# A change to a kernel

A Trainium2 kernel in raw Bass. Each change is traced through the code before it is run; then its result is given, and at the end why.

## The inputs

From the reference program:

~~~python
kernel_name = 'mk_gnn_resnorm_d4_gnn_r8_a47b42'
~~~

The reference program's inputs, by name, type and shape:

~~~text
x: float32 [6250, 96]
src: int32 [106250]
dst: int32 [106250]
edge_attr_17: float32 [106250, 17]
edge_attr_32: float32 [106250, 32]
L0_gnn_W1_msg: float32 [96, 96]
L0_gnn_W1_edge: float32 [32, 96]
L0_gnn_W1_root: float32 [96, 96]
L0_gnn_b1: float32 [96]
L0_gnn_W2_msg: float32 [96, 96]
L0_gnn_W2_edge: float32 [32, 96]
L0_gnn_W2_root: float32 [96, 96]
L0_gnn_b2: float32 [96]
L1_gnn_W1: float32 [96, 17]
L1_gnn_b1: float32 [96]
L1_gnn_W2: float32 [96, 96]
L1_gnn_b2: float32 [96]
L1_gnn_Ws: float32 [96, 96]
L1_gnn_bs: float32 [96]
L1_gnn_Wn: float32 [96, 96]
L1_gnn_bn: float32 [96]
L3_gnn_weight: float32 [96, 96]
L3_gnn_bias: float32 [96]
~~~

## The kernel

This version passes the check below. Parts that the changes do not touch are left out, as marked.

~~~python
from contextlib import ExitStack
import concourse.bass as bass
from concourse import mybir
F32 = mybir.dt.float32
BF16 = mybir.dt.bfloat16
I32 = mybir.dt.int32
I16 = mybir.dt.int16
ALU = mybir.AluOpType
ACT = mybir.ActivationFunctionType
AX = mybir.AxisListType
N, E, D = 6250, 106250, 96
DE32 = 32
COPIES = (0, 64, 96)
PART_AT = (0, 64, 96)
P = 128
QT = 4
Q = QT * P
CT = 4 * QT
CHUNK = CT * P
PAIRS = -(-E // (2 * CHUNK))
EP = PAIRS * 2 * CHUNK
TILES = EP // P
QUARTERS = 8 * PAIRS
STORES = (PAIRS, PAIRS + 3)
GT = 5
GROUPS = 10
GPAIRS = GROUPS // 2
NT = GT * GROUPS
NP = NT * P
GN = GT * P
GF = GT * D
SPLIT_AT = {2: (1, 0, 0), 3: (1, 0, 1), 4: (1, 0, 2), 6: (1, 1, 0), 7: (1, 1, 1), 0: (0, 1, 2)}
# ... lines 33 to 38 left out
SPARSE = 3
# ... lines 40 to 42 left out
WINDOW, WINDOWS = 8, 16
HALF = WINDOW * WINDOWS // 2
HI = 49
# ... lines 46 to 53 left out
BUILT = 25
# ... lines 55 to 66 stand in the diff
    tables = [nc.dram_tensor(f"table{p}", [NP, D], F32).ap() for p in range(PASSES)]
    rows = nc.dram_tensor("scanned_rows", [EP + 1, D], F32).ap()
    keep_sum_d = nc.dram_tensor("keep_sum_d", [1, EP], BF16).ap()
    keep_max_d = nc.dram_tensor("keep_max_d", [1, EP], BF16).ap()
# ... lines 71 to 74 left out
    ordered_ea = {EDGE32: nc.dram_tensor("ordered_ea32_t", [DE32, EP], F32).ap(),
                  EDGE17: nc.dram_tensor("ordered_ea17_t", [DE32, EP], F32).ap()}
    ordered_src = nc.dram_tensor("ordered_src_t", [P, TILES], I32).ap()
    ordered_dst = nc.dram_tensor("ordered_dst", [1 + EP], I32).ap()
# ... lines 79 to 84 stand in the diff
    out_v = out.rearrange("(t p) f -> p t f", p=P)
    bn_dim = nc.vector.BN_STATS_DIM
    ctx = ExitStack()
    with ctx:
        def sb(name, shape, dt=F32, at=None):
            return (at or ctx).enter_context(nc.sbuf_tensor(name, shape, dt))
        def sem(name, at=None):
            return (at or ctx).enter_context(nc.semaphore(name))
        x_sb = sb("x_sb", [P, NT, D])
        r_sb = sb("r_sb", [P, NT, D])
        agg = sb("agg", [P, 2, GT, D])
        node = sb("node", [P, 2, GT, D])
# ... lines 97 to 108 left out
        ids = sb("ids", [P, 2, TILES], I32)
        part = sb("part", [P, TILES], I32)
        lo = {k: sb(f"lo_{k}", [P, TILES], BF16) for k in ("dst", "src")}
        hi = {k: sb(f"hi_{k}", [P, TILES], BF16) for k in ("dst", "src")}
        flag = sb("flag", [P, TILES])
# ... lines 114 to 120 left out
        roots = sb("roots", [P, 3, NT])
        dis, inn, outn = norms[:, 0, :], norms[:, 1, :], norms[:, 2, :]
        dis2 = sb("dis2", [P, NT])
# ... lines 124 to 131 stand in the diff
        start_at = sb("start_at", [P, NT], I32)
        start_ix = sb("start_ix", [GATHERED, SETS], I32)
        key_ix = sb("key_ix", [GATHERED, SETS, KEY_READS], I32)
        zero_row = sb("zero_row", [1, D])
        falls = sb("falls", [P, 1])
        nearest = sb("nearest", [P, 1])
# ... lines 138 to 140 left out
        W = {}
# ... lines 142 to 147 left out
        with ExitStack() as sparse:
            src_ix = sb("src_ix", [P, 2, CT], I32, sparse)
            gath = sb("gath", [P, 2, CT, D], at=sparse)
            hid = sb("hid", [D + 1, 2, Q], at=sparse)
            scan = sb("scan", [D + 1, 2, CHUNK], at=sparse)
            back = sb("back", [P, 2, CT * D], at=sparse)
            hot_lo = sb("hot_lo", [P, 2, 2, QT, P], BF16, sparse)
            hot_hi = sb("hot_hi", [P, 2, 2, QT, NT], BF16, sparse)
            with ExitStack() as of_general:
# ... lines 157 to 167 left out
                one_lo = sb("one_lo", [P, P], at=of_general)
                one_lo_t = sb("one_lo_t", [P, P], at=of_general)
                one_hi = sb("one_hi", [P, NT], at=of_general)
                place = sb("place", [P, NT], at=of_general)
                rank = sb("rank", [P, 1], at=of_general)
                found = sb("found", [P, 1], at=of_general)
                to = sb("to", [P, 1], I32, of_general)
# ... lines 175 to 181 stand in the diff
                with ExitStack() as at_second:
                    key_got = sb("key_got", [GATHERED, SETS, KEY_READS, ROW_EDGES, 2], at=at_second)
                adj = sb("adj", [P, 2, HALF, HI], BF16, of_fast)
# ... lines 185 to 190 stand in the diff
        banks = ctx.enter_context(nc.psum_tensor("banks", [P, 8, 512], F32))
        back_ps = [banks[:, b, 0:QT * D] for b in (0, 1)]
        w_ps = [banks[:, b, 0:QT * D] for b in (2, 3)]
        turn_ps = [banks[0:D, b, :] for b in (4, 5)]
        hid_ps = [banks[0:D, b, :] for b in (6, 7)]
# ... lines 196 to 200 left out
        node_turn_ps = banks[0:D, 2:4, :].rearrange("p b c -> p (b c)")[:, 0:GN]
# ... lines 202 to 204 left out
        before_ps = banks[:, 2, 0:2 * NT]
        lines_ps = banks[:, 2, 0:2 * P]
# ... lines 207 to 213 stand in the diff
        s_near = sem("s_near")
        of_general = ExitStack()
        s_falls = sem("s_falls")
# ... lines 217 to 240 left out
        s_const = sem("s_const")
# ... lines 242 to 248 left out
        s_ea = [sem(f"s_ea{b}") for b in (0, 1)]
        s_keep = [sem(f"s_keep{b}") for b in (0, 1)]
        s_gath = [sem(f"s_gath{k}") for k in range(8)]
        s_hid_ps = sem("s_hid_ps")
        s_hid = sem("s_hid")
# ... lines 254 to 258 left out
        s_w = sem("s_w")
        s_msg = sem("s_msg")
        s_turn = sem("s_turn")
# ... lines 262 to 264 left out
        s_rows = [sem(f"s_rows{b}") for b in (0, 1)]
# ... lines 266 to 271 stand in the diff
        s_roots = sem("s_roots")
        def in_parts(name, *which):
            return {n: sem(f"{name}_{n}", of_general if n > SPARSE else ctx) for n in which}
        s_end_ix = in_parts("s_end_ix", 1, 2, 3, 4, 5, 6)
        s_agg = {n: [sem(f"s_agg{b}_{n}", of_general if n > SPARSE else ctx) for b in (0, 1)] for n in (1, 2, 3, 4, 5, 6)}
# ... lines 277 to 302 left out
        s_window_out = sem("s_window_out")
# ... lines 304 to 333 left out
        def over_groups(eng, *stages):
            def step(i, b, known):
                for stage, lag in stages:
                    g = 2 * i + b - lag if known else None
                    if not known or 0 <= g < GROUPS:
                        stage(i + (b - lag) // 2, (b - lag) % 2, known and g < 2)
            for s in range(4):
                step(s // 2, s % 2, True)
            with eng.Fori(2, GPAIRS) as i:
                step(i, 0, False)
                step(i, 1, False)
            for s in range(GROUPS, GROUPS + max(lag for _, lag in stages)):
                step(s // 2, s % 2, True)
        def edge_columns(i, k):
            c = DE32 * (2 * (i % 2) + k // 4)
            return ea_of[c:c + DE32, k % 4 * Q:k % 4 * Q + Q], lambda n: w_edge_of[c:c + DE32, n, :]
        def pair_loaded(p, i):
            return PAIRS // 2 * p + i // 2 + 1
        def under(i, k, n):
            return type(i) is int and 8 * i + k < n
# ... lines 354 to 380 left out
        def _(sp):
# ... lines 382 to 412 left out
            with sp.If(is_general > 0):
# ... lines 414 to 440 left out
                for p in range(PASSES):
                    keep_d = keep_max_d if IS_MAX[p] else keep_sum_d
                    def loads_of_pair(i, first, last):
                        for b in (0, 1):
# ... lines 445 to 468 left out
                            sp.dma_start(keep[:, b, :], keep_d[0:1, at].to_broadcast([D, CHUNK])).then_inc(s_keep[b], 16)
# ... lines 470 to 473 left out
            with sp.Else():
                for n, w in enumerate((w_l0_edge1, w_l0_edge2, w_edge_in)):
# ... lines 476 to 483 stand in the diff
                            if KIND[p] == EDGE17:
# ... lines 485 to 497 stand in the diff
                        nodes(p)
                def load_adjacency(n, t, j):
                    place, a = HI * n + 3 * t + j, (n + j) % ABUFS
                    if n > 0 or type(t) is not int or t > 0:
                        sp.wait_ge(d_mm, place - 2)
                        sp.sem_inc(s_passed, 1)
                    sp.dma_start(adj_in[:, a, :, :].rearrange("p c h -> p (c h)"),
                                 adjacency[bass.ds(3 * t + j, 1), :, :, :, :].rearrange("o p a c h -> (o p) (a c h)"))\
# ... lines 506 to 512 stand in the diff
                    with sp.Fori(1, TRIOS) as t:
# ... lines 514 to 519 left out
        def _(pool):
            pool.memset(ident[:, :], 1.0)
# ... lines 522 to 528 stand in the diff
            pool.tensor_copy(iota_key[:, :], first_keys())
            pool.tensor_copy(iota_b[:, :], iota_i[:, :]).then_inc(s_const, 1)
            pool.affine_select(out=ident[:, :], in_=ident[:, :], compare_op=ALU.is_equal, fill=0.0, base=0,
                               pattern=[[-1, P]], channel_multiplier=1).then_inc(s_const, 1)
            pool.affine_select(out=upper[:, :], in_=upper[:, :], compare_op=ALU.is_ge, fill=0.0, base=0,
                               pattern=[[1, P]], channel_multiplier=-1).then_inc(s_const, 1)
            pool.wait_ge(s_order, 1)
            def nodes(p):
                n = p + 1
                for b in (0, 1):
                    pool.wait_ge(s_rows[b], 16 * (STORES[b] * (p + 1) + b))
                def gather_ends(i, b, first):
                    if not first:
                        pool.wait_ge({2: s_nturn, 5: s_node}.get(p, s_agg_used)[n], 2 * i + b - 1)
                    pool.wait_ge(s_end_ix[n], 2 * i + b + 1)
                    pool.sem_inc(s_passed, 1)
                    for t in range(GT):
                        pool.indirect_dma_start(
                            agg[:, b, t, :], None, rows[:, :],
                            bass.IndirectOffsetOnAxis(ap=end_ix[:, b, t:t + 1], axis=0),
                        ).then_inc(s_agg[n][b], 16)
                over_groups(pool, (gather_ends, 0))
# ... lines 551 to 580 left out
            with pool.Else():
                pool.wait_ge(s_ids, 32)
                for p in range(SPARSE):
                    for b in (0, 1):
                        pool.wait_ge(s_table[p][b], 16 * GPAIRS)
                    def gather_pair(i, first, last):
                        for b in (0, 1):
                            for k in range(4):
                                if not first and KIND[p] == EDGE17:
                                    pool.wait_ge(s_msg, 8 * i + 4 * b + k - 7)
                                elif not first:
                                    pool.wait_ge(s_turn, QUARTERS * p + 8 * i + 4 * b + k - 7)
                                for t in range(QT * k, QT * k + QT):
                                    n = CT * (2 * i + b) + t
                                    pool.indirect_dma_start(
                                        gath[:, b, t, :], None, tables[p][:, :],
# ... lines 597 to 603 stand in the diff
                        for g in range(SETS):
# ... lines 605 to 610 left out
        def _(pe):
# ... lines 612 to 630 left out
            def settle():
                pe.wait_ge(s_first_weights, 32)
                pe.wait_ge(s_ones_row, 1)
                for g in range(GROUPS):
# ... lines 635 to 641 stand in the diff
                    pe.wait_ge(s_deg, 1)
                    pe.matmul(prefix_ps[:, 0:NT], upper[:, :], deg[:, :], start=True, stop=True)
# ... lines 644 to 658 stand in the diff
                    pe.wait_ge(s_nt[n], 2 * i + b + 1)
# ... lines 660 to 669 left out
                stages = {0: [(turn_nodes, 0), (multiply_r, 1), (multiply_y, 0)],
# ... lines 671 to 677 stand in the diff
                pe.wait_ge(s_y[0], GROUPS)
                with pe.Fori(0, QUARTERS) as q:
# ... lines 680 to 701 left out
                    def hidden(i, k):
                        b, at = k // 4, k % 4 * Q
                        if at == 0:
                            pe.wait_ge(s_part[2], 2 * i + b + 1)
                        if not under(i, k, 2):
                            pe.wait_ge(s_hid, 8 * i + k - 1)
                        for n in range(3):
                            m = pe.matmul(hid_ps[k % 2], w_parts[n][:, :], parts[:, b, at:at + Q],
                                          start=n == 0, stop=n == 2)
                        m.then_inc(s_hid_ps, 1)
# ... lines 712 to 726 left out
                    def turn(i, k):
                        if KIND[p] == PLAIN:
                            pe.wait_ge(s_gath[k], 16 * QT * (PAIRS * p + i + 1))
                        else:
                            pe.wait_ge(s_msg, base + 8 * i + k + 1)
                        if not under(i, k, 2):
                            pe.wait_ge(s_scan, base + 8 * i + k - 1)
                        for t in range(QT):
                            if KIND[p] == PLAIN:
                                rows_in = gath[:, k // 4, QT * (k % 4) + t, :]
                            else:
                                rows_in = msg[:, k % 2, t * D:(t + 1) * D]
                            m = pe.transpose(turn_ps[k % 2][:, t * P:(t + 1) * P], rows_in, ident[:, :])
                        m.then_inc(s_turn, 1)
# ... lines 741 to 784 left out
            with pe.Else():
                settle()
# ... lines 787 to 831 stand in the diff
                        g8 = (k - LAG) % 8
                        b, g = g8 // 4, g8 % 4
                        pe.wait_ge(s_scan, base + 8 * i + k - LAG + 1)
                        if not (first and k < LAG + 2):
                            pe.wait_ge(s_evac, base + 8 * i + k - LAG - 1)
# ... lines 837 to 840 left out
                    def count(i, k, first, last):
# ... lines 842 to 845 left out
                        for s in (0, 1):
                            for t in range(QT):
                                m = pe.matmul(hists_ps[s], hot_lo[:, h, s, t, :], hot_hi[:, h, s, t, :],
                                              start=first and k == 2 and t == 0, stop=last and k == 1 and t == QT - 1,
                                              skip_group_check=True)
                        m.then_inc(s_hist, 1)
                    def count_windows(i, k):
                        if p == 0:
                            return
                        for j in (0, 1):
                            n = WINDOWS * BUILT * (p - 1) + WINDOWS * i + 2 * k + j
                            pe.wait_ge(s_window_hot, n + 1)
                            if not (p == 1 and under(i, k, 1)):
                                pe.wait_ge(s_window_out, n - 1)
                            for a in range(KEY_TILES):
# ... lines 861 to 866 stand in the diff
                            if c >= 1:
# ... lines 868 to 886 left out
                        turn_keys()
# ... lines 888 to 902 stand in the diff
                                count_windows(i + (k - 1) // 8, (k - 1) % 8)
                            turn(i, k)
# ... lines 905 to 958 left out
        def _(act):
            act.dma_start(part[:, :], dst_now).then_inc(s_seq, 16)
# ... lines 961 to 966 stand in the diff
                   .then_inc(s_y[0], 1)
            act.dma_start(ids[:, 0, :], dst_t).then_inc(s_ids, 16)
            act.dma_start(ids[:, 1, :], src_t).then_inc(s_ids, 16)
# ... lines 970 to 1038 left out
            with act.If(is_general > 0):
# ... lines 1040 to 1048 left out
                for p in range(PASSES):
                    base = QUARTERS * p
                    def hidden_relu(i, k):
                        act.wait_ge(s_hid_ps, 8 * i + k + 1)
                        if not under(i, k, 2):
                            act.wait_ge(s_w, base + 8 * i + k - 1)
                        act.activation(hid[0:D, k % 2, :], hid_ps[k % 2], ACT.Relu, bias=W["edge_in_b"][:, 0:1])\
                           .then_inc(s_hid, 1)
# ... lines 1057 to 1106 left out
                    nodes(p)
            with act.Else():
# ... lines 1109 to 1119 stand in the diff
                        g8 = (k - LAG) % 8
# ... lines 1121 to 1124 left out
                        act.wait_ge(s_back, base + 8 * i + k - LAG + 1)
# ... lines 1126 to 1133 left out
                    def take_windows(i, k):
                        half, tile = k // 4, BUILT * (p - 1) + i
                        for j in (0, 1):
                            n = WINDOWS * tile + 2 * k + j
                            if k % 4 == 0 and j == 0 and not (p == 1 and under(i, 0, 1)):
                                act.wait_ge(s_adj[half], 16 * tile)
                            act.wait_ge(s_window_mm, n + 1)
                            at = WINDOW * ((2 * k + j) % (WINDOWS // 2))
                            act.activation(adj[:, half, at:at + WINDOW, :].rearrange("p d h -> p (d h)"), window_ps[j], ACT.Copy)\
                               .then_inc(s_window_out, 1)
                        if k % 4 == 3:
                            act.wait_ge(s_window_out, WINDOWS * tile + 2 * k + 2)
                            act.dma_start(adjacency[bass.ds(tile, 1), :, half, :, :].rearrange("o p c h -> (o p) (c h)"),
                                          adj[:, half, :, :].rearrange("p c h -> p (c h)")).then_inc(s_adj[half], 16)
# ... lines 1148 to 1157 left out
                    if p == 1:
                        for g in range(SETS):
                            act.wait_ge(s_key_turn, g + 1)
# ... lines 1161 to 1173 stand in the diff
                    all_pairs(pair, leave_lines if p == 0 else None)
                    for k in range(LAG):
                        evacuate(PAIRS, k, False)
                    if p == 0:
# ... lines 1178 to 1180 left out
                        act.dma_start(window_at.rearrange("o (t m) -> (o m) t", m=WINDOWS), start_at[0:P:WINDOW, :],
                                      allow_slow_non_contiguous=True)\
# ... lines 1183 to 1189 left out
                    def stage(i, b, w):
                        act.wait_ge(d_var[n], 2 * i + b + 1)
                        act.activation(dev[:, b, 0:w], mean_var[:, b, 0:w, 1], ACT.Sqrt, bias=eps[:, 0:1]).then_inc(d_dev[n], 1)
# ... lines 1193 to 1215 left out
                def leave_turned(i, b, w):
# ... lines 1217 to 1220 left out
                    act.activation(node_t[0:D, b, 0:w * P], dense_turn_ps[:, 0:w * P], ACT.Copy).then_inc(d_nt, 1)
                over_units(act, 4, (deviation(1), 0), (normalise_x, 0))
                over_units(act, 4, (deviation(2), 1), (normalise_y, 1), (leave_turned, 0))
# ... lines 1224 to 1229 stand in the diff
            ve.memset(node_t[D:D + 1, :, :], 1.0).then_inc(s_const, 1)
            ve.wait_ge(s_seq, 32)
# ... lines 1232 to 1244 stand in the diff
            ve.tensor_scalar(general[:, :], falls_ps, 0.5, None, ALU.is_gt).then_inc(s_order, 1)
# ... lines 1246 to 1298 left out
            def nodes(p, dense=False):
# ... lines 1300 to 1370 left out
                def factors(i, b, first):
# ... lines 1372 to 1374 left out
                    ve.scalar_tensor_tensor(shift[:, b, :], mean_var[:, b, :, 0], -1.0, rstd[:, b, :],
                                            ALU.mult, ALU.mult).then_inc(s_rstd[n], 1)
                def parts_zero(i, b, first):
                    ve.wait_ge(s_y[n], 2 * i + b + 1)
                    into_parts(bass.ds((2 * i + b) * GT, GT), GT, 0).then_inc(d_r[0], 1)
# ... lines 1380 to 1386 stand in the diff
                                  4: [(hop, 0), (factors, 0)],
                                  5: [(scale_in, 0), (dense_sum, 1), (factors, 1)]}[p])
            is_general = ve.value_load(general[0:1, 0:1], min_val=0, max_val=1)
            with ve.If(is_general > 0):
# ... lines 1391 to 1398 left out
                ve.tensor_scalar(lower[:, :], upper[:, :], -1.0, 1.0, ALU.mult, ALU.add).then_inc(o_hist_all, 1)
# ... lines 1400 to 1403 left out
                with ve.Fori(0, TILES) as t:
# ... lines 1405 to 1411 stand in the diff
                    ve.tensor_copy(dst_f[:, :], ids[:, 0, bass.ds(t, 1)])
# ... lines 1413 to 1431 left out
                for p in range(PASSES):
                    base = QUARTERS * p
                    keep_op, take_op = (ALU.min, ALU.max) if IS_MAX[p] else (ALU.mult, ALU.add)
                    def message(i, k):
                        ve.wait_ge(s_w, base + 8 * i + k + 1)
                        ve.wait_ge(s_gath[k], 16 * QT * (PAIRS * p + i + 1))
                        if not under(i, k, 2):
                            ve.wait_ge(s_turn, base + 8 * i + k - 1)
                        ve.tensor_tensor(msg[:, k % 2, :], w_ps[k % 2],
                                         gath[:, k // 4, QT * (k % 4):QT * (k % 4) + QT, :].rearrange("p t f -> p (t f)"),
                                         ALU.add if KIND[p] == EDGE32 else ALU.mult).then_inc(s_msg, 1)
# ... lines 1443 to 1518 left out
                    elif p == 3:
                        ve.wait_ge(s_hist, 2 * QUARTERS)
# ... lines 1521 to 1523 left out
                        ve.drain()
# ... lines 1525 to 1544 stand in the diff
                            ve.wait_ge(s_keep[i % 2], 16 * pair_loaded(p, i))
                        if at == 0:
                            if not first:
                                ve.wait_ge(s_back, base + 8 * i + k - 4)
# ... lines 1549 to 1561 left out
                    def window_hots(i, k):
                        for j in (0, 1):
                            n = WINDOWS * BUILT * (p - 1) + WINDOWS * i + 2 * k + j
                            h = 2 * (k % 2) + j
                            if not (p == 1 and under(i, k, 2)):
                                ve.wait_ge(s_window_mm, n - 3)
# ... lines 1568 to 1574 stand in the diff
                        ve.scalar_tensor_tensor(flag[:, :], ids[:, 0, :], float(KEY_HI), hi["src"][:, :], ALU.mult, ALU.add)
                        ve.tensor_copy(part[:, :].bitcast(F32), lo["src"][:, :]).then_inc(s_key, 1)
                    if p == 1:
# ... lines 1578 to 1581 left out
                        for g in range(SETS):
# ... lines 1583 to 1600 stand in the diff
                        ve.tensor_copy(deg[:, :], hists_ps[0]).then_inc(s_deg, 1)
# ... lines 1602 to 1636 left out
                    def stage(i, b, w):
                        ve.wait_ge(d_dev[n], 2 * i + b + 1)
                        ve.reciprocal(rstd[:, b, 0:w], dev[:, b, 0:w])
                        ve.drain()
                        ve.scalar_tensor_tensor(shift[:, b, 0:w], mean_var[:, b, 0:w, 0], -1.0, rstd[:, b, 0:w],
                                                ALU.mult, ALU.mult).then_inc(d_rstd[n], 1)
# ... lines 1643 to 1693 left out
    src, dst = padded(src, EP, NP - 1), padded(dst, EP, NP - 1)
    ea17, ea32 = padded(edge_attr_17, EP), padded(edge_attr_32, EP)
    x = padded(x, NP)
    before = np.concatenate([np.full((1,), -1, dst.dtype), dst[:-1]])
# ... lines 1698 to 1720 left out
~~~

## The check

Each version is built for the chip and then run in the instruction-level simulator with its race detector on. The run must end, and the outputs must be finite and agree with the reference within bounds. A version can fail by a data race, a semaphore race, a deadlock, NaN or inf, wrong values, a read of memory that it has not written, or a refusal by the build. The simulator fills memory that was never written with NaN and refuses most reads of bytes that still belong to an earlier tile. The race detector takes semaphore waits and drains, with what follows from them, as order. Queue order serves between TensorE's matmuls and transposes, except in the row-tile case below; on another engine it does not order a compute instruction's write after an earlier compute instruction's read, whatever the distance. It also counts as data races, when nothing orders them, two engines on one PSUM bank and 32-partition quadrant, reads included; two matmuls from different row tiles of one tiling mode into one bank and quadrant; and two Pool instructions in which different Q7 cores both read or both write the same 16 partitions, the cores being counted from each operand's start partition. A wait on an engine's compute instruction covers its earlier compute instructions. Most reads of SBUF or PSUM bytes last written under another tensor's name are refused, padding included.

## Change 1, to the kernel above

~~~diff
--- before.py
+++ after.py
@@ -55,12 +55,28 @@
 ABUFS = 3
 TRIOS = 16
 UNITS = TRIOS + 1
+PER = 17
+MARGIN = 6
+SPAN = 2 * P
 PASSES = 6
 EDGE32, EDGE17, PLAIN = "edge32", "edge17", "plain"
 KIND = [EDGE32, EDGE32, EDGE17, PLAIN, PLAIN, PLAIN]
 IS_MAX = [True, True, False, False, False, False]
 NORMED = (1, 2, 4, 5)
 HISTOGRAM = {0: "dst", 3: "src"}
+def base_of(tile):
+    return (tile + PER - MARGIN) // PER - 1
+def blocks_of(tile):
+    base, place = base_of(tile), tile % PER
+    both = (base,) if MARGIN <= place < PER - MARGIN else (base, base + 1)
+    return [h for h in both if h >= 0]
+def first_tile(h):
+    return max(0, PER * h - MARGIN)
+def last_tile(h):
+    return min(TILES, PER * (h + 1) + MARGIN) - 1
+ENDING = {q: [h for h in range(NT) if last_tile(h) // QT == q] for q in range(QUARTERS)}
+OVER = [h for h in range(NT) if PER * (h + 1) + MARGIN < TILES]
+UNDER = [h for h in range(NT) if PER * (h + 1) - MARGIN < TILES]
 def gnn_kernel(nc, x_nodes, x_t, src_t, dst_t, dst_now, dst_before, ea17_t, ea32_t, ea17_rows, ea32_rows,
                w_l0_msg1, w_l0_root1, w_l0_edge1, w_l0_msg2, w_l0_root2, w_l0_edge2,
                w_edge_in, b_edge_in, w_edge_out, w_self, w_neigh, w_l3, out):
@@ -79,6 +95,8 @@
     dst_seq = dst_now.rearrange("p n -> (p n)").unsqueeze(0)
     def dst_from(first):
         return bass.AP(dst_now.tensor, dst_now.offset + first, [[NEAR_STEP, P], [1, NEAR]])
+    def dst_past(tile, blocks):
+        return bass.AP(dst_now.tensor, dst_now.offset + P * tile, [[P * PER, len(blocks)], [1, 1]])
     rows_v = rows[0:EP, :].rearrange("(q p j) f -> p q (j f)", p=P, j=QT)
     tables_v = [t.rearrange("(t p) f -> p t f", p=P) for t in tables]
     x_v = x_nodes.rearrange("(t p) f -> p t f", p=P)
@@ -124,8 +142,12 @@
         ident = sb("ident", [P, P])
         upper = sb("upper", [P, P])
         ones = sb("ones", [P, P])
-        iota_i = sb("iota_i", [P, P], I32)
-        iota_b = sb("iota_b", [P, P], BF16)
+        iota_i = sb("iota_i", [P, SPAN], I32)
+        iota_b = sb("iota_b", [P, SPAN], BF16)
+        next_block = sb("next_block", [P, 1], I32)
+        dst_over = sb("dst_over", [P, 1], I32)
+        dst_under = sb("dst_under", [P, 1], I32)
+        strays = sb("strays", [P, 2])
         iota_key = sb("iota_key", [P, KEYS], I16)
         window_key = sb("window_key", [GATHERED, SETS], I32)
         window_key_f = sb("window_key_f", [GATHERED, SETS])
@@ -175,7 +197,6 @@
             with ExitStack() as of_fast:
                 ea_of = sb("ea_of", [P, CHUNK], at=of_fast)
                 w_edge_of = sb("w_edge_of", [P, 3, D], at=of_fast)
-                keep_of = sb("keep_of", [D, 2, 2 * CHUNK], BF16, of_fast)
                 key_t = sb("key_t", [P, 2, KEY_TILES, NT * WINDOWS], at=of_fast)
                 with ExitStack() as at_first:
                     key_lines = sb("key_lines", [P, KEY_BLOCKS, 2, ROW_EDGES, 2], at=at_first)
@@ -185,6 +206,12 @@
                 hot_key = sb("hot_key", [P, 4, KEY_TILES, KEYS], BF16, of_fast)
                 hot_src = sb("hot_src", [P, 4, KEY_TILES, P], BF16, of_fast)
                 msg_now = sb("msg_now", [P, 2, QT * D], at=of_fast)
+                with ExitStack() as of_max:
+                    keep_of = sb("keep_of", [D, 2, 2 * CHUNK], BF16, of_max)
+                with ExitStack() as of_sum:
+                    agg_all = sb("agg_all", [P, NT, D], at=of_sum)
+                hot_dst = back[:, :, :].rearrange("p b x -> p (b x)")[:, 0:2 * QT * SPAN]\
+                    .rearrange("p (h t c) -> p h t c", h=2, t=QT)
         with ExitStack() as dense:
             adj_in = sb("adj_in", [P, ABUFS, P, HI], BF16, dense)
             r_parts = sb("r_parts", [P, 2, NT, 3, D], BF16, dense)
@@ -207,7 +234,8 @@
         key_t_ps = [banks[:, b, 0:2 * KEY_TILES * GATHERED] for b in (6, 7)]
         iota_ps = banks[:, 3, 2 * P:3 * P]
         window_ps = [banks[:, b, 0:KEYS] for b in (2, 3)]
-        hid1_ps, w1_ps = banks[0:D, 6, :], banks[:, 7, 0:QT * D]
+        seg_ps = [banks[:, b, 0:D] for b in (0, 1)]
+        wide_w_ps = [banks[:, b, 0:QT * D] for b in (4, 5)]
         sum_ps = banks[:, 0:6, 0:3 * D].rearrange("p (u j) c -> p u j c", u=2)
         dense_turn_ps = banks[0:D, 6, 0:3 * P]
         dense_y_ps = banks[:, 7, 0:3 * D]
@@ -266,6 +294,9 @@
         s_passed = sem("s_passed")
         s_hot = sem("s_hot")
         s_hist = sem("s_hist")
+        s_block = sem("s_block")
+        s_seg = sem("s_seg")
+        s_seg_out = sem("s_seg_out")
         s_deg = sem("s_deg")
         s_prefix = sem("s_prefix")
         s_ends = sem("s_ends")
@@ -476,8 +507,6 @@
                     for c in range(4):
                         sp.dma_start(w_edge_of[DE32 * c:DE32 * (c + 1), n, :], w).then_inc(s_w_edge, 16)
                 for p in range(SPARSE):
-                    keep_d = keep_max_d if IS_MAX[p] else keep_sum_d
-                    ea_t = ea17_t if KIND[p] == EDGE17 else ea32_t
                     def loads_of_pair(i, first, last):
                         h, at = i % 2, 2 * CHUNK * i
                         if i > 1:
@@ -485,13 +514,16 @@
                                 sp.wait_ge(s_hid_ps, 8 * (i - 1))
                             else:
                                 sp.wait_ge(s_turn, QUARTERS * p + 8 * (i - 1))
+                        ea_t = ea17_t if KIND[p] == EDGE17 else ea32_t
                         sp.dma_start(ea_of[2 * DE32 * h:2 * DE32 * (h + 1), :],
                                      ea_t[:, at:at + 2 * CHUNK].rearrange("f (b e) -> b f e", b=2)).then_inc(s_ea[h], 16)
+                        if KIND[p] == EDGE17:
+                            return
                         if i > 1:
                             sp.wait_ge(s_scan, QUARTERS * p + 8 * (i - 1))
                         if p == 0 and first:
                             sp.wait_ge(s_keep_out, 32)
-                        sp.dma_start(keep_of[:, h, :], keep_d[0:1, at:at + 2 * CHUNK].to_broadcast([D, 2 * CHUNK]))\
+                        sp.dma_start(keep_of[:, h, :], keep_max_d[0:1, at:at + 2 * CHUNK].to_broadcast([D, 2 * CHUNK]))\
                           .then_inc(s_keep[h], 16)
                     all_pairs(loads_of_pair)
                     if p < 2:
@@ -506,7 +538,7 @@
                       .then_inc(d_adj[a], 16)
                 for half in (0, 1):
                     sp.wait_ge(s_adj[half], 16 * 2 * BUILT)
-                sp.wait_ge(s_agg[SPARSE][0], 16 * GT)
+                sp.wait_ge(s_seg, QUARTERS)
                 for n in range(SPARSE):
                     for j in range(3):
                         load_adjacency(n, 0, j)
@@ -522,7 +554,8 @@
             pool.memset(upper[:, :], 1.0)
             pool.memset(ones[:, :], 1.0)
             pool.memset(zero_row[:, :], 0.0)
-            pool.iota(iota_i[:, :], [[1, P]], base=0, channel_multiplier=0).then_inc(s_const, 1)
+            pool.iota(next_block[:, :], [[0, 1]], base=P, channel_multiplier=P).then_inc(s_block, 1)
+            pool.iota(iota_i[:, :], [[1, SPAN]], base=0, channel_multiplier=0).then_inc(s_const, 1)
             pool.iota(first_keys(), [[KEY_HI, WINDOW], [1, HI]], base=0, channel_multiplier=0)
             pool.iota(window_key[:, :], [[GATHERED, SETS]], base=0, channel_multiplier=1)
             pool.drain()
@@ -597,7 +630,8 @@
                                         bass.IndirectOffsetOnAxis(ap=ids[:, 1, n:n + 1], axis=0),
                                     ).then_inc(s_gath[4 * b + k], 16)
                     all_pairs(gather_pair)
-                    nodes(p)
+                    if p < 2:
+                        nodes(p)
                     if p == 0:
                         pool.wait_ge(s_key_rows, 16)
                         pool.wait_ge(s_key_ix, 1)
@@ -635,7 +669,7 @@
                     if g >= 2:
                         pe.wait_ge(s_copied[0], g - 1)
                     products(s_mm[0], r_ps[g % 2], x_columns(g, k=D + 1), "root1")
-            def nodes(p, prefix_ps):
+            def nodes(p, prefix_ps, fast=False):
                 n = p + 1
                 if p == 0:
                     pe.wait_ge(s_weights, 16 * (len(loads) - 3))
@@ -644,15 +678,15 @@
                     pe.matmul(prefix_ps[:, NT:2 * NT], ones[:, :], deg[:, :], start=True, stop=True).then_inc(s_prefix, 1)
                     pe.wait_ge(s_ends, 1)
                 def turn_nodes(i, b, first):
-                    if p == 2:
+                    if p == 2 and not fast:
                         pe.wait_ge(s_agg[n][b], 16 * GT * (i + 1))
-                    else:
+                    elif p != 2:
                         pe.wait_ge(s_node[n], 2 * i + b + 1)
                     if not (first and b == 0):
                         pe.wait_ge(s_nt[n], 2 * i + b)
                     for t in range(GT):
-                        m = pe.transpose(node_turn_ps[:, t * P:(t + 1) * P],
-                                         agg[:, b, t, :] if p == 2 else node[:, b, t, :], ident[:, :])
+                        of_node = node[:, b, t, :] if p != 2 else agg_all[:, (2 * i + b) * GT + t, :] if fast else agg[:, b, t, :]
+                        m = pe.transpose(node_turn_ps[:, t * P:(t + 1) * P], of_node, ident[:, :])
                     m.then_inc(s_nturn[n], 1)
                 def multiply_y(i, b, first):
                     w = {0: "msg2", 2: "neigh", 5: "l3"}[p]
@@ -671,7 +705,12 @@
                           1: [(multiply_r, 2), (turn_nodes, 0)],
                           2: [(turn_nodes, 0), (multiply_y, 0)],
                           5: [(turn_nodes, 0), (multiply_y, 0)]}.get(p)
-                if stages:
+                if fast and p == 2:
+                    pe.wait_ge(s_seg_out, NT)
+                    for g in range(GROUPS):
+                        for stage, _ in stages:
+                            stage(g // 2, g % 2, g < 2)
+                elif stages:
                     over_groups(pe, *stages)
             is_general = pe.value_load(general[0:1, 0:1], min_val=0, max_val=1)
             with pe.If(is_general > 0):
@@ -787,45 +826,19 @@
                 for p in range(SPARSE):
                     base = QUARTERS * p
                     pe.wait_ge(s_copied[p], GROUPS)
-                    def hidden(i, k):
-                        columns, weights = edge_columns(i, k)
+                    def turn(i, k):
+                        b = k // 4
                         if k == 0:
                             pe.wait_ge(s_ea[i % 2], 16 * pair_loaded(p, i))
-                        if not under(i, k, 1):
-                            pe.wait_ge(s_hid, 8 * i + k)
-                        pe.matmul(hid1_ps, weights(2), columns, start=True, stop=True)\
-                          .then_inc(s_hid_ps, 1)
-                    def edge_rows(i, k):
-                        pe.wait_ge(s_hid, 8 * i + k + 1)
-                        if not under(i, k, 1):
-                            pe.wait_ge(s_msg, 8 * i + k)
-                        for t in range(QT):
-                            m = pe.matmul(w1_ps[:, t * D:(t + 1) * D], hid[:, k % 2, t * P:(t + 1) * P], W["edge_out"][:, :],
-                                          start=True, stop=True)
-                        m.then_inc(s_w, 1)
-                    def turn(i, k):
-                        b = k // 4
-                        if KIND[p] == EDGE32 and k == 0:
-                            pe.wait_ge(s_ea[i % 2], 16 * pair_loaded(p, i))
-                        if KIND[p] == EDGE17:
-                            pe.wait_ge(s_msg, 8 * i + k + 1)
-                        else:
-                            pe.wait_ge(s_gath[k], 16 * QT * (PAIRS * p + i + 1))
+                        pe.wait_ge(s_gath[k], 16 * QT * (PAIRS * p + i + 1))
                         if not under(i, k, 2):
                             pe.wait_ge(s_scan, base + 8 * i + k - 1)
                         for t in range(QT):
-                            if KIND[p] == EDGE17:
-                                rows_in = msg_now[:, k % 2, t * D:(t + 1) * D]
-                            else:
-                                rows_in = gath[:, b, QT * (k % 4) + t, :]
-                            m = pe.matmul(turn_ps[k % 2][:, t * P:(t + 1) * P], rows_in,
-                                          ident[:, :], start=t == 0, stop=KIND[p] == EDGE17 and t == QT - 1,
-                                          is_transpose=True, skip_group_check=True)
-                        if KIND[p] == EDGE32:
-                            columns, weights = edge_columns(i, k)
-                            m = pe.matmul(turn_ps[k % 2], weights(p), columns, start=False, stop=True,
-                                          skip_group_check=True)
-                        m.then_inc(s_turn, 1)
+                            pe.matmul(turn_ps[k % 2][:, t * P:(t + 1) * P], gath[:, b, QT * (k % 4) + t, :],
+                                      ident[:, :], start=t == 0, stop=False, is_transpose=True, skip_group_check=True)
+                        columns, weights = edge_columns(i, k)
+                        pe.matmul(turn_ps[k % 2], weights(p), columns, start=False, stop=True,
+                                  skip_group_check=True).then_inc(s_turn, 1)
                     def turn_back(i, k, first):
                         if first and k < LAG:
                             return
@@ -861,6 +874,47 @@
                                 m = pe.matmul(window_ps[j], hot_src[:, 2 * (k % 2) + j, a, :], hot_key[:, 2 * (k % 2) + j, a, :],
                                               start=a == 0, stop=a == KEY_TILES - 1)
                             m.then_inc(s_window_mm, 1)
+                    def sum_by_node():
+                        def hidden(q):
+                            i, k = q // 8, q % 8
+                            columns, weights = edge_columns(i, k)
+                            if k == 0:
+                                pe.wait_ge(s_ea[i % 2], 16 * pair_loaded(p, i))
+                            if q >= 2:
+                                pe.wait_ge(s_hid, q - 1)
+                            pe.matmul(hid_ps[q % 2], weights(2), columns, start=True, stop=True).then_inc(s_hid_ps, 1)
+                        def edge_rows(q):
+                            pe.wait_ge(s_hid, q + 1)
+                            if q >= 2:
+                                pe.wait_ge(s_msg, q - 1)
+                            for t in range(QT):
+                                m = pe.matmul(wide_w_ps[q % 2][:, t * D:(t + 1) * D], hid[:, q % 2, t * P:(t + 1) * P],
+                                              W["edge_out"][:, :], start=True, stop=True)
+                            m.then_inc(s_w, 1)
+                        def sum_quarter(q):
+                            pe.wait_ge(s_msg, q + 1)
+                            for t in range(QT):
+                                tile = QT * q + t
+                                for h in blocks_of(tile):
+                                    if tile == first_tile(h) and h >= 2:
+                                        pe.wait_ge(s_seg_out, h - 1)
+                                    c = P * (h - base_of(tile))
+                                    m = pe.matmul(seg_ps[h % 2], hot_dst[:, q % 2, t, c:c + P], msg_now[:, q % 2, t * D:(t + 1) * D],
+                                                  start=tile == first_tile(h), stop=tile == last_tile(h), skip_group_check=True)
+                            m.then_inc(s_seg, 1)
+                        for q in range(3):
+                            hidden(q)
+                        for q in range(2):
+                            edge_rows(q)
+                        for q in range(QUARTERS):
+                            if q + 3 < QUARTERS:
+                                hidden(q + 3)
+                            if 1 <= q <= 8 * BUILT:
+                                count_windows((q - 1) // 8, (q - 1) % 8)
+                            if q + 2 < QUARTERS:
+                                edge_rows(q + 2)
+                            sum_quarter(q)
+                        pe.wait_ge(s_window_out, WINDOWS * BUILT * p)
                     def turn_lines():
                         pe.wait_ge(s_key, 1)
                         for c in range(KEY_BLOCKS):
@@ -888,15 +942,11 @@
                     if p == 0:
                         pe.wait_ge(s_w_edge, 16 * 12)
                     if KIND[p] == EDGE17:
-                        hidden(0, 0)
-                        hidden(0, 1)
-                        edge_rows(0, 0)
+                        sum_by_node()
+                        nodes(p, before_ps, fast=True)
+                        continue
                     def pair(i, first, last):
                         for k in range(8):
-                            if KIND[p] == EDGE17 and not (last and k > 5):
-                                hidden(i + (k + 2) // 8, (k + 2) % 8)
-                            if KIND[p] == EDGE17 and not (last and k == 7):
-                                edge_rows(i + (k + 1) // 8, (k + 1) % 8)
                             turn_back(i, k, first)
                             count(i, k, first, False)
                             if not (first and k == 0) and not (last and k > 0):
@@ -961,6 +1011,10 @@
             act.dma_start(flag[:, :].bitcast(I32), dst_before).then_inc(s_seq, 16)
             act.dma_start(near(0), dst_from(0)).then_inc(s_near, 16)
             act.dma_start(near(1), dst_from(CROWD)).then_inc(s_near, 16)
+            act.dma_start(dst_over[0:len(OVER), :], dst_past(PER + MARGIN, OVER), allow_slow_non_contiguous=True)\
+               .then_inc(s_near, 16)
+            act.dma_start(dst_under[0:len(UNDER), :], dst_past(PER - MARGIN, UNDER), allow_slow_non_contiguous=True)\
+               .then_inc(s_near, 16)
             for g in range(GROUPS):
                 act.wait_ge(s_mm[0], g + 1)
                 act.activation(of_group(x_sb, 0, g), y_ps[g % 2].rearrange("p (t f) -> p t f", f=D), ACT.Copy)\
@@ -1109,11 +1163,6 @@
                 settle()
                 for p in range(SPARSE):
                     base = QUARTERS * p
-                    def hidden_relu(i, k):
-                        act.wait_ge(s_hid_ps, 8 * i + k + 1)
-                        if not under(i, k, 2):
-                            act.wait_ge(s_w, 8 * i + k - 1)
-                        act.activation(hid[0:D, k % 2, :], hid1_ps, ACT.Relu, bias=W["edge_in_b"][:, 0:1]).then_inc(s_hid, 1)
                     def evacuate(i, k, first):
                         if first and k < LAG:
                             return
@@ -1161,13 +1210,33 @@
                             act.activation(key_t[:, :, :, g * GATHERED:(g + 1) * GATHERED],
                                            key_t_ps[g % 2].rearrange("p (k a w) -> p k a w", k=2, a=KEY_TILES), ACT.Copy)\
                                .then_inc(s_key_t, 1)
+                    def sum_by_node():
+                        def hidden_relu(q):
+                            act.wait_ge(s_hid_ps, q + 1)
+                            if q >= 2:
+                                act.wait_ge(s_w, q - 1)
+                            act.activation(hid[0:D, q % 2, :], hid_ps[q % 2], ACT.Relu, bias=W["edge_in_b"][:, 0:1])\
+                               .then_inc(s_hid, 1)
+                        def leave_sums(q):
+                            for h in ENDING[q]:
+                                act.wait_ge(s_seg, q + 1)
+                                act.activation(agg_all[:, h, :], seg_ps[h % 2], ACT.Copy).then_inc(s_seg_out, 1)
+                        for q in range(3):
+                            hidden_relu(q)
+                        for q in range(QUARTERS):
+                            if q + 3 < QUARTERS:
+                                hidden_relu(q + 3)
+                            if q > 0:
+                                leave_sums(q - 1)
+                            if 1 <= q <= 8 * BUILT:
+                                take_windows((q - 1) // 8, (q - 1) % 8)
+                        leave_sums(QUARTERS - 1)
                     if KIND[p] == EDGE17:
-                        hidden_relu(0, 0)
-                        hidden_relu(0, 1)
+                        sum_by_node()
+                        nodes(p)
+                        continue
                     def pair(i, first, last):
                         for k in range(8):
-                            if KIND[p] == EDGE17 and not (last and k > 5):
-                                hidden_relu(i + (k + 2) // 8, (k + 2) % 8)
                             evacuate(i, k, first)
                             if p > 0 and not (first and k == 0) and not (last and k > 0):
                                 take_windows(i + (k - 1) // 8, (k - 1) % 8)
@@ -1224,6 +1293,7 @@
         @block.vector
         def _(ve):
             ve.memset(eps[:, :], EPS)
+            ve.memset(strays[:, :], 0.0)
             ve.memset(ends[:, NT:], 0)
             ve.memset(w_in[DE32:COPIES[1], :], 0.0)
             ve.memset(hid[D:D + 1, :, :], 1.0)
@@ -1232,13 +1302,19 @@
             ve.tensor_tensor(keep_s[:, :], part[:, :], flag[:, :].bitcast(I32), ALU.is_lt)
             ve.drain()
             ve.tensor_reduce(falls[:, :], keep_s[:, :], AX.X, ALU.max)
-            ve.wait_ge(s_near, 32)
+            ve.wait_ge(s_near, 64)
+            ve.wait_ge(s_block, 1)
+            ve.tensor_tensor(strays[0:len(OVER), 0:1], next_block[0:len(OVER), :], dst_over[0:len(OVER), :], ALU.is_gt)
+            ve.tensor_tensor(strays[0:len(UNDER), 1:2], dst_under[0:len(UNDER), :], next_block[0:len(UNDER), :], ALU.is_ge)
             ve.tensor_tensor(near(0), near(0), near(1), ALU.bitwise_xor)
             ve.drain()
             ve.tensor_reduce(nearest[:, :], near(0), AX.X, ALU.min)
             ve.drain()
-            ve.scalar_tensor_tensor(falls[:, :], nearest[:, :], float(WINDOW), falls[:, :], ALU.is_lt, ALU.max)\
-              .then_inc(s_falls, 1)
+            ve.scalar_tensor_tensor(falls[:, :], nearest[:, :], float(WINDOW), falls[:, :], ALU.is_lt, ALU.max)
+            ve.drain()
+            ve.tensor_tensor(falls[:, :], falls[:, :], strays[:, 0:1], ALU.max)
+            ve.drain()
+            ve.tensor_tensor(falls[:, :], falls[:, :], strays[:, 1:2], ALU.max).then_inc(s_falls, 1)
             ve.memset(scan[D:D + 1, :, :], 1.0)
             ve.memset(back[D:D + 1, :, :], 1.0).then_inc(s_ones_row, 1)
             ve.wait_ge(s_falls_sum, 1)
@@ -1380,7 +1456,7 @@
                 if p == 2 and dense:
                     for half in (0, 1):
                         ve.wait_ge(s_adj[half], 16 * 2 * BUILT)
-                over_groups(ve, (end_ix_ahead, 0), *{0: [(add_and_rectify, 0)],
+                over_groups(ve, *[(end_ix_ahead, 0)] * (not (dense and p == 2)), *{0: [(add_and_rectify, 0)],
                                   1: [(add_and_rectify, 0), (factors, 0)],
                                   2: [(dense_sum, 0), (factors, 0)] + [(parts_zero, 1)] * dense,
                                   3: [(hop, 0)],
@@ -1405,7 +1481,7 @@
                     ve.wait_ge(o_load, 48 * t + 48)
                     for n, at in ((0, DST_AT), (1, SRC_AT)):
                         ve.tensor_copy(edge_row[:, at:at + 1].bitcast(I32), ids[:, n, bass.ds(t, 1)])
-                    ve.tensor_scalar(one_lo[:, :], iota_b[:, :], lo["dst"][:, bass.ds(t, 1)], None, ALU.is_equal)
+                    ve.tensor_scalar(one_lo[:, :], iota_b[:, 0:P], lo["dst"][:, bass.ds(t, 1)], None, ALU.is_equal)
                     ve.tensor_scalar(one_hi[:, :], iota_b[:, 0:NT], hi["dst"][:, bass.ds(t, 1)], None, ALU.is_equal)\
                       .then_inc(o_one, 1)
                     ve.tensor_copy(dst_all_f[:, :], dst_all[:, :])
@@ -1525,20 +1601,12 @@
                     nodes(p)
             with ve.Else():
                 settle()
-                ve.tensor_copy(iota_ps, iota_b[:, :])
+                ve.tensor_copy(iota_ps, iota_b[:, 0:P])
                 ve.drain()
                 ve.memset(key_lines[TILES % P:P, KEY_BLOCKS - 1, :, :, :], -1.0)
                 for p in range(SPARSE):
                     base = QUARTERS * p
                     keep_op, take_op = (ALU.min, ALU.max) if IS_MAX[p] else (ALU.mult, ALU.add)
-                    def message(i, k):
-                        ve.wait_ge(s_w, 8 * i + k + 1)
-                        ve.wait_ge(s_gath[k], 16 * QT * (PAIRS * p + i + 1))
-                        if not under(i, k, 2):
-                            ve.wait_ge(s_turn, base + 8 * i + k - 1)
-                        ve.tensor_tensor(msg_now[:, k % 2, :], w1_ps,
-                                         gath[:, k // 4, QT * (k % 4):QT * (k % 4) + QT, :].rearrange("p t f -> p (t f)"),
-                                         ALU.mult).then_inc(s_msg, 1)
                     def scan_quarter(i, k, first):
                         b, at = k // 4, k % 4 * Q
                         if k == 0:
@@ -1568,7 +1636,7 @@
                             for a in range(KEY_TILES):
                                 ve.tensor_scalar(hot_key[:, h, a, :], iota_key[:, :], key_t[:, 0, a, bass.ds(n, 1)],
                                                  None, ALU.is_equal)
-                                last = ve.tensor_scalar(hot_src[:, h, a, :], iota_b[:, :], key_t[:, 1, a, bass.ds(n, 1)],
+                                last = ve.tensor_scalar(hot_src[:, h, a, :], iota_b[:, 0:P], key_t[:, 1, a, bass.ds(n, 1)],
                                                         None, ALU.is_equal)
                             last.then_inc(s_window_hot, 1)
                     def make_keys():
@@ -1583,18 +1651,43 @@
                             last = ve.tensor_scalar(key_got[:, g, :, :, 0], key_got[:, g, :, :, 0],
                                                     window_key_f[:, g:g + 1], None, ALU.subtract)
                         last.then_inc(s_key_rel, 1)
+                        for a in range(NT):
+                            tiles = slice(max(0, PER * a - (PER - MARGIN)), min(TILES, PER * a + MARGIN))
+                            ve.tensor_scalar(flag[:, tiles], ids[:, 0, tiles], float(-P * (a - 1)), None, ALU.add)
                         ve.wait_ge(s_key_t, SETS)
+                    def sum_by_node():
+                        def hots_of_dst(q):
+                            if q >= 2:
+                                ve.wait_ge(s_seg, q - 1)
+                            ve.tensor_tensor(hot_dst[:, q % 2, :, :],
+                                             flag[:, QT * q:QT * (q + 1)].unsqueeze(2).to_broadcast([P, QT, SPAN]),
+                                             iota_b[:, :].unsqueeze(1).to_broadcast([P, QT, SPAN]), ALU.is_equal)
+                        def message(q):
+                            i, k = q // 8, q % 8
+                            ve.wait_ge(s_w, q + 1)
+                            ve.wait_ge(s_gath[k], 16 * QT * (PAIRS * p + i + 1))
+                            ve.tensor_tensor(msg_now[:, q % 2, :], wide_w_ps[q % 2],
+                                             gath[:, k // 4, QT * (k % 4):QT * (k % 4) + QT, :].rearrange("p t f -> p (t f)"),
+                                             ALU.mult).then_inc(s_msg, 1)
+                        hots_of_dst(0)
+                        message(0)
+                        for q in range(QUARTERS):
+                            if q + 1 < QUARTERS:
+                                hots_of_dst(q + 1)
+                                message(q + 1)
+                            if q < 8 * BUILT:
+                                window_hots(q // 8, q % 8)
+                    if KIND[p] == EDGE17:
+                        sum_by_node()
+                        nodes(p, dense=True)
+                        continue
                     def pair(i, first, last):
                         for k in range(8):
                             if p > 0 and not last:
                                 window_hots(i, k)
-                            if KIND[p] == EDGE17 and not (last and k == 7):
-                                message(i + (k + 1) // 8, (k + 1) % 8)
                             scan_quarter(i, k, first)
                             if p == 0:
                                 one_hots(i, k, first)
-                    if KIND[p] == EDGE17:
-                        message(0, 0)
                     all_pairs(pair, make_keys if p == 0 else None)
                     if p == 0:
                         ve.wait_ge(s_hist, QUARTERS)
~~~

### Trace

1. Hunks in order.
- Constants and helpers: PER=17, MARGIN=6, SPAN=256, `base_of`, `blocks_of`, `first_tile`, `last_tile`, `ENDING`, `OVER`, `UNDER`.
- `dst_past`: a strided DRAM view of `dst_now`.
- SBUF: `iota_i` and `iota_b` widened to 256; new `next_block`, `dst_over`, `dst_under`, `strays`. `keep_of` moves after `msg_now`; `agg_all` shares its place; `hot_dst` is a view of `back`.
- PSUM: `seg_ps` in banks 0,1, `wide_w_ps` in 4,5. New semaphores `s_block`, `s_seg`, `s_seg_out`.
- SP: no keep loads in pass 2; the adjacency load waits on `s_seg`.
- Pool: two iotas; `nodes` only for p<2.
- PE, ACT, VE: pass 2 becomes an unrolled `sum_by_node`; old hidden, edge_rows and message code leaves. VE checks strays and fills `flag`.

2. Numbers. PAIRS=26, EP=106496, TILES=832, QUARTERS=208, NT=50. `first_tile`: 0, 11, 28, ..., 810, 827. `last_tile`: 22, 39, ..., 831, 831. Tile 0: base -1, blocks [0], c=128. Tile 11: base 0, blocks 0 and 1. Tile 23: base 1, block 1 alone. Tile 831: 842//17-1=48, place 15, blocks 48 and 49. First and last matmuls of each block agree with start and stop.

3. Does `flag` match that base? Slice a covers tiles [17a-11, 17a+6), where (t+11)//17=a, and the value is dst-128(a-1). a=49 reaches 839, clipped to 832. Every column is written, and 0..255 are exact in BF16. Padding dst 6399 is 128*49+127, inside block 49.

4. Do the stray checks protect the single-block tiles? OVER has h=0..47 and reads tile 17(h+1)+6; UNDER has h=0..48 and reads tile 17(h+1)-6. The highest flat indices are 105216 and 105856, below 106496. Tiles 17h+6 to 17h+10 are then inside block h, and 17h+11 to 17h+22 inside h and h+1. A violation raises `falls`, which selects the general branch.

5. Stray operands: `s_near` gets four DMAs, 64, and VE waits 64; `next_block` is awaited by `s_block`. The memset of `strays` stands before earlier drains. `strays` writes are followed by a drain before use, and each chained `falls` update has a drain between. Partition starts are 0.

6. `flag` rewrite against PE reads of the key lines: the gathers into `key_got` depend on `s_key_rows`, which depends on the turned lines. VE handles `key_got` before the new writes; the wait itself is in lines 1578-1581, left out. `hots_of_dst` reads `flag` a whole pass later, after waits on `s_back` that follow the scans.

7. PE, ACT and VE start of pass 2. PE: hidden(0), hidden(1), hidden(2) waits `s_hid`>=1. ACT relu(2) waits `s_w`>=1, given by edge_rows(0), which needs only `s_hid`>=1. Iteration 0: hidden(3) needs `s_hid` 2; edge_rows(2) needs `s_hid` 3 and `s_msg` 1; message(0) needs `s_w` 1. Sum 0 needs `s_msg` 1. All are reachable.

8. Middle trip, q=100. PE hidden(103) needs `s_hid` 102, relu(101), at ACT iteration 98. count_windows(99) needs VE iteration 99, whose hots(100) needs `s_seg` 99 and message(100) `s_w` 101, both given by PE iteration 98. It also needs outputs of windows index 98 from ACT iteration 99, which needs hidden(102), `s_w` 101 and `s_seg` 99 at most. edge_rows(102) needs `s_msg` 101, VE iteration 99. No cycle appears.

9. Segment banks. Block 0 ends at tile 22 in quarter 5; ACT waits `s_seg`>=6. PE next writes bank 0 at tile 28 in quarter 7 after `s_seg_out`>=1. Tiles 23 to 27 touch only bank 1. For every h the gap from 17h+22 to 17h+28 crosses a quarter boundary. Could PE wait for a release ACT cannot reach? leave_sums(5) follows relu(9), whose hidden(9) PE issued in iteration 6. At the end ENDING[207] holds 48 and 49, and `s_seg_out` reaches 50=NT.

10. Other rings. msg_now[q%2] and hot_dst[q%2] are rewritten after `s_seg`>=q-1, so sum q-2 is complete; wide_w is rewritten after `s_msg`>=q-1; hid after `s_w`>=q-1. Pool gathers wait `s_msg` 8i+4b+k-7, exactly the message that used that slot. SP reloads `ea_of` after `s_hid_ps`>=8(i-1). Loaded counts stay 13 per pass and half.

11. Window counts: indexes 0..199 on all three engines, p=2 windows 400..799. PE ends with `s_window_out`>=800 before `node_turn_ps` takes banks 2 and 3. Banks 4 to 7 are free by `s_msg` and `s_hid`, banks 0,1 by `s_seg_out`>=50. PSUM rule: two engines must not share a bank and quadrant at once, as the Trainium skill's PSUM page states; these waits meet it.

12. `hot_dst` over `back`: 2048 of 3072 floats, same tensor name. Row stores reading `back` are covered by Pool's `s_rows` waits, then gathers of nodes(1), which the VE node work follows. `agg_all` over `keep_of`: ACT waits `s_seg`, PE waited `s_msg`, VE's earlier scans precede that. All 50 columns are written before PE reads them.

13. Does `keep_of` at its new place meet `key_lines` or `key_got`? `key_lines` has ROW_EDGES=64 if two rows make a tile: 7*2*64*2*4=7168 bytes. adj alone is 12544. With KEY_TILES=2, `key_got` is about 14336 against adj+hots+msg of 23936. The constants are left out; with two tiles there is no overlap.

14. Dense overlay. adj_in takes 37632 bytes, over src_ix, gath, hid, scan and 4736 bytes of `back`. SP waits `s_seg`>=208, after the last reads of hid, gath and hot_dst. r_parts ends at 95232, while with KEY_TILES=2 `agg_all` begins at about 96960, so PE's node turns are not overwritten. VE writes r_parts after `s_y`, which follows every window_hot that read `key_t`.

15. Removed work: VE `end_ix_ahead` and Pool `nodes(2)` go together, and PE's fast branch drops its `s_agg` wait. `[...] * False` gives an empty list. PE calls turn then multiply per group with the old counts. Lines 1300 to 1370 are left out, so a hidden prelude cannot be checked. Remaining `iota_b[:, :]` uses in left-out lines cannot be seen either; the printed ones are narrowed.

16. Space: `agg_all` adds 2816 bytes over `keep_of`, plus 768 for iotas and a few small tiles; no total can be formed.

17. Weighing: no printed line fails. The riskiest access is `hot_dst` in `back` with `agg_all` beside the dense overlay; `sp.wait_ge(s_seg, QUARTERS)` and `pe.wait_ge(s_seg_out, NT)` close it. The forecast is a pass, with leftover risk in space and unseen lines.

Verdict before the run: it passes the check (chance of passing: 75 in 100).

### Result

The version passed the check. It also gave the right result on a Trainium2 chip.

## Why change 1 passed

A near version failed with a data race:

~~~text
RaceCondition: Single-core race (core 0)
READ(next_block) without proper synchronization with prior op WRITE(next_block) which is Pool instruction #10, but this READ is only synchronized with Pool instructions through #4.
Prior Instruction I-1471 :  PL Iota out=[dt.int32@next_block_set:[[1, 128], [1, 1]]] pattern=[[0, 1]] base=128 channel_multiplier=128 
Current Instruction I-39203 : DVE TensorTensor wait:S[s_const]>=1 out=[dt.float32@strays_set:[[2, 48], [1, 1]]] in=[dt.int32@next_block_set:[[1, 48], [1, 1]], dt.int32@dst_over_set:[[1, 48], [1, 1]]] op=AluOpType.is_gt 
~~~

From that version to this one:

~~~diff
--- before.py
+++ after.py
@@ -295,4 +295,5 @@
         s_hot = sem("s_hot")
         s_hist = sem("s_hist")
+        s_block = sem("s_block")
         s_seg = sem("s_seg")
         s_seg_out = sem("s_seg_out")
@@ -554,5 +555,5 @@
             pool.memset(ones[:, :], 1.0)
             pool.memset(zero_row[:, :], 0.0)
-            pool.iota(next_block[:, :], [[0, 1]], base=P, channel_multiplier=P)
+            pool.iota(next_block[:, :], [[0, 1]], base=P, channel_multiplier=P).then_inc(s_block, 1)
             pool.iota(iota_i[:, :], [[1, SPAN]], base=0, channel_multiplier=0).then_inc(s_const, 1)
             pool.iota(first_keys(), [[KEY_HI, WINDOW], [1, HI]], base=0, channel_multiplier=0)
@@ -1303,5 +1304,5 @@
             ve.tensor_reduce(falls[:, :], keep_s[:, :], AX.X, ALU.max)
             ve.wait_ge(s_near, 64)
-            ve.wait_ge(s_const, 1)
+            ve.wait_ge(s_block, 1)
             ve.tensor_tensor(strays[0:len(OVER), 0:1], next_block[0:len(OVER), :], dst_over[0:len(OVER), :], ALU.is_gt)
             ve.tensor_tensor(strays[0:len(UNDER), 1:2], dst_under[0:len(UNDER), :], next_block[0:len(UNDER), :], ALU.is_ge)
~~~

The easiest place to break was VectorE's first read of `next_block`, written by a Pool iota. This version gives that iota its own `.then_inc(s_block, 1)`, and `ve.wait_ge(s_block, 1)` stands before both comparisons into `strays`. No other printed line increments `s_block`, so the value 1 can come only from that iota.

The near version waited on `s_const` at 1 and counted on the following `iota_i` instruction, whose increment would cover the earlier `next_block` write. But `s_const` has several producers. VectorE itself runs `ve.memset(node_t[D:D+1, :, :], 1.0).then_inc(s_const, 1)` before the comparison, and that alone meets the wait.

The message names the pair: I-39203, with `wait:S[s_const]>=1`, reads `next_block` while synchronized with Pool only through #4; I-1471, Pool #10, wrote it. What gave the order through #4 is not shown. The count comes from the code, the missing order from the message; the check's text has waits and what follows from them as order. The wait on `s_near` at 64 covers ACT-issued DMAs, not the iota.

The trace in hindsight. The forecast was right. Step 5 decided it: "`next_block` is awaited by `s_block`", though it did not say why a shared counter would fail, and step 17 ranked other accesses as riskiest. Recounted: 48 OVER and 49 UNDER entries, flat indices 105216 and 105856, `s_seg_out` reaching 50, windows 400 to 799, and 4736 bytes of `back` under `adj_in`. Steps 13 and 14 rested on guessed `KEY_TILES` and `ROW_EDGES`; step 6 rested on a left-out wait; steps 15 and 16 left the hidden prelude and the space total open. The pass settles those doubts for this version: it built, and no race or refused read was reported.

To carry over. When a new cross-engine read relies on a shared setup semaphore, list every increment of it, the waiting engine's own included, and check that the awaited value cannot be reached without the producer of the bytes read.
